# A change to a kernel

A Trainium2 kernel in raw Bass. Each change is traced through the code before it is run; then its result is given, and at the end why.

## The inputs

The reference program's inputs, by name, type and shape:

~~~text
L0_attn_x: float32 [8, 1024, 128]
L0_attn_qkv_w: float32 [128, 384]
L0_attn_qkv_b: float32 [384]
L0_attn_gate_w: float32 [128, 128]
L0_attn_gate_b: float32 [128]
L0_attn_ln_g: float32 [128]
L0_attn_ln_b: float32 [128]
L0_ffn_router_w: float32 [8, 128]
L0_ffn_router_b: float32 [8]
L0_ffn_temperature: float32 [1]
L0_ffn_wg: float32 [8, 128, 256]
L0_ffn_wp: float32 [8, 128, 256]
L0_ffn_wo: float32 [8, 256, 128]
~~~

## The kernel

This version passes the check below. Parts that the changes do not touch are left out, as marked.

~~~python
from contextlib import ExitStack
import concourse.bass as bass
from concourse import mybir
F32 = mybir.dt.float32
F32R = mybir.dt.float32r
BF16 = mybir.dt.bfloat16
I32 = mybir.dt.int32
U32 = mybir.dt.uint32
ALU = mybir.AluOpType
ACT = mybir.ActivationFunctionType
AX_X = mybir.AxisListType.X
LN_EPS = 1e-5
DEN_EPS = 1e-6
# ... lines 14 to 17 left out
def sparse_block_kernel(nc, x, qkv_w, qkv_b, gate_w, gate_b, ln_g, ln_b,
                        router_w, router_b, temperature, wg, wp, wo, out):
    P = nc.NUM_PARTITIONS
    B, T, D = x.shape
    E, _, FF = wg.shape
    C = T // P
    NT = B * C
    G = 4
    GW = G * P
    NG = NT // G
    GB = C // G
    D1 = D + 1
# ... lines 30 to 33 left out
    W = 2 * P
# ... lines 35 to 38 left out
    NE = PAIRS + SINGLES
    MIXED = NE - FULL
    NB = 19
# ... lines 42 to 47 left out
    BASE, Z = slice(0, D), slice(D, 2 * D)
    GATE_UP, TOKEN, GATE_LOW, SLOT_UP = range(2 * D, 2 * D + 4)
    ROW_UP, ROW = 2 * D + 2, 2 * D + 4
# ... lines 51 to 53 left out
    W_EXPERT = DOWN.stop
# ... lines 55 to 62 left out
    def width(n):
        return 1 + (listed(n) < PAIRS)
    def tiles_before(n):
        return sum(width(m) for m in range(n))
# ... lines 67 to 70 left out
    GONE_LAST, GONE_BUT_LAST = gone_after(NE - 1), gone_after(NE - 1 - NB)
    assert all((gone_after(n), gone_after(n - NB)) == (GONE_LAST, GONE_BUT_LAST) for n in range(NE - AHEAD, NE))
    with ExitStack() as ctx:
# ... lines 74 to 79 left out
        rows = sb("rows", [P, NT, ROW])
        with ExitStack() as late:
            def last_use(name, shape, dt=F32):
                return late.enter_context(nc.sbuf_tensor(name, shape, dt))
            with nc.sbuf_tensor("w_plain", [P, 2, 4 * FF], F32) as w_plain:
                pass
            w_now = last_use("w_now", [P, 2, 4 * FF], F32R)
            lead_row = last_use("lead_row", [P, LEAD, 2, ROW])
            with nc.sbuf_tensor("xT_plain", [P, 2, W], F32) as xT_plain:
                pass
            xT_high = last_use("xT_high", [P, 2, W], F32R)
        with nc.sbuf_tensor("z_split", [P, NT, P], F32R) as z_split:
            pass
        zT = sb("zT", [P, NT, P])
        ident = sb("ident", [P, P])
# ... lines 95 to 98 left out
        with nc.sbuf_tensor("w_high", [P, 4 * D], F32R) as w_high:
            pass
        w_raw = sb("w_raw", [P, 4 * D])
        w_in = sb("w_in", [P, 4 * D])
        with nc.sbuf_tensor("w_low", [P, 4 * D], F32R) as w_low:
            pass
        w_sum = sb("w_sum", [P, 4 * D])
        bias_row = sb("bias_row", [P, 4 * D])
# ... lines 107 to 109 left out
        rw_raw = sb("rw_raw", [E, D])
# ... lines 111 to 118 left out
        w_lv = sb("w_lv", [P, E + D])
        with nc.sbuf_tensor("w_split", [P, E, W_EXPERT], F32R) as w_split:
            pass
        with nc.sbuf_tensor("w_first", [P, E * W_EXPERT - NT * LV], F32), nc.sbuf_tensor("lv", [P, NT, LV], F32) as lv:
# ... lines 123 to 216 left out
        with ExitStack() as early:
# ... lines 218 to 228 left out
            state = first("state", [P, C, D1])
            den = first("den", [P, G])
            rden = first("rden", [P, G])
        xT_low = sb("xT_low", [P, 2, W], F32R)
        relu = sb("relu", [P, 2, FB * W])
        hT = sb("hT", [P, 3, FB, W])
        w_whole = sb("w_whole", [P, E, 2 * FF])
        psum = ctx.enter_context(nc.psum_tensor("psum", [P, 8, 512], F32))
# ... lines 237 to 241 left out
        (stat_step, var_ready, sqrt_out, scale_ready, z_act, z_dve, z_pool, zT_ready, zT_act, zT_dve, base_done) = steps(
            "stat_step var_ready sqrt_out scale_ready z_act z_dve z_pool zT_ready zT_act zT_dve base_done")
        lv_ready = [sem(f"lv_ready{g}") for g in range(NG)]
        (v_biased, w_lv_ready, lv_act, lv_dve) = steps("v_biased w_lv_ready lv_act lv_dve")
        ew_loaded = [sem(f"ew_loaded{e}") for e in range(E)]
        (route_dve, route_act, route_pe) = steps("route_dve route_act route_pe")
        (projections_rounded, projections_divided, z_rounded, z_divided) = steps(
            "projections_rounded projections_divided z_rounded z_divided")
        (g_ready, k_ready, q_ready, th_done, kg_done, ek_done, eq_done, kp_done, qp_done) = steps(
            "g_ready k_ready q_ready th_done kg_done ek_done eq_done kp_done qp_done")
        (a_ready, a_masked, kt_ready, kt_saved, s_ready, s_saved, o_ready, den_step, row_done,
         o_chunk, chunk_step) = steps(
            "a_ready a_masked kt_ready kt_saved s_ready s_saved o_ready den_step row_done "
            "o_chunk chunk_step")
        (whole_loaded, w_rounded, w_divided, class_counted, pack_ready, gate_step, gates_summed, gates_inverted) = steps(
            "whole_loaded w_rounded w_divided class_counted pack_ready gate_step gates_summed gates_inverted")
        row_in = [sem(f"row_in{q}") for q in range(NB)]
        row_out = [sem(f"row_out{q}") for q in range(NB)]
        (row_turned, xT_rounded, xT_ready, w_copied, g_up, u_up, relu_done, h_done, wo_done,
         y_saved, landed) = steps(
            "row_turned xT_rounded xT_ready w_copied g_up u_up relu_done h_done wo_done y_saved landed")
        WQ, WK, WG, WV = (slice(i * D, (i + 1) * D) for i in range(4))
        REST = slice(0, 3 * D)
# ... lines 265 to 269 left out
        assert all(n > FREED_BY[e] for n, e in SPLIT_AFTER.items()) and FREED_BY[E - 1] == NG - 1
        BLOCKS = [(0, C), (C, 2 * C)] + [(t0, t0 + 2 * C) for t0 in range(2 * C, NT, 2 * C)]
# ... lines 272 to 282 left out
        assert all(sorted(sum(lines, ())) == list(range(NG)) for lines in (
# ... lines 284 to 292 left out
        PLACED_STEP = CLASS_STEP + 2
        SLOTS_STEP = PLACED_STEP + 3
        WIDE_STEP = SLOTS_STEP + 9
        TABLES_STEP = WIDE_STEP + 46
        ROUTE_BANK = 2
        COUNT = slice(K * NT, K * NT + K2)
# ... lines 299 to 304 stand in the diff
        def z_high(n):
            return group(n % 2, z_split)
        def z_low(n):
            return group(n, z_split)
        def bank_q(n):
            return 1 if n <= EARLY else 2
        PE_COL_MAX, PE_COL_SPREAD, PE_COL_SUM = 1, 2, 3
        PE_COUNTS = PE_COL_SUM + SINKHORN_ITERS
        PE_CLASSES = PE_COUNTS + 1
        PE_SLOTS = PE_CLASSES + 1
        PE_WIDE = PE_SLOTS + 1
        def states_before(n):
# ... lines 317 to 322 stand in the diff
            at = 2 * ((n - LEAD) % NB)
            return rows[:, at:at + 2, :]
        def pack_reader(engine):
            packs = {}
            def expert(a, i):
                at = listed(a * NE + i)
                k = a * NPACK + at // PACK
                if k not in packs:
                    _, (packs[k],) = nc.values_load_multi_w_load_instructions(
                        packed_no[:, k:k + 1], engines=[engine], min_val=0, max_val=E ** PACK - 1, bass_reorder=False,
                        skip_runtime_bounds_check_because="eight class numbers below 8 in base 8")
                return (packs[k] >> (3 * (at % PACK))) & (E - 1)
            return expert
        block = ctx.enter_context(nc.Block())
        @block.sync
        def _(sp):
            for b in range(B):
                sp.dma_start(rows[:, b * C:(b + 1) * C, BASE], x_view[b]).then_inc(x_in[b], 16)
            def load_expert(e):
                sp.dma_start(w_expert[:, e, LOW][:, 0:FF], wg[e]).then_inc(ew_loaded[e], 16)
                sp.dma_start(w_expert[:, e, LOW][:, FF:2 * FF], wp[e]).then_inc(ew_loaded[e], 16)
                sp.dma_start(w_expert[:, e, DOWN].rearrange("p (b d) -> p b d", b=FB),
                             wo[e].rearrange("(b p) d -> p b d", p=P)).then_inc(ew_loaded[e], 16)
            load_expert(0)
            sp.wait_ge(const_ready, NCONST)
            sp.dma_start(by_lower.rearrange("(n p) r -> p n r", p=P),
                         blank[:].unsqueeze(1).to_broadcast([P, 2 * (NBLOCK + 1), ROW])).then_inc(lower_cleared, 16)
            sp.dma_start(by_upper.rearrange("(n p) r -> p n r", p=P),
                         blank[:, 0:ROW_UP].unsqueeze(1).to_broadcast([P, 2 * (NBLOCK + 1), ROW_UP])).then_inc(upper_cleared, 16)
            def load_row(n, source, columns):
                q, tiles = n % NB, width(n)
                if n >= NB:
                    sp.wait_ge(row_out[q], gone_after(n - NB))
                first = sp.value_load(row_tile[:, n // NE, listed(n):listed(n) + 1], min_val=0, max_val=2 * NBLOCK)
                if n == 0:
                    sp.wait_ge(q_ready, NG - 1)
                if n < LEAD:
                    sp.wait_ge(scattered, sp.value_load(lead_need[:, n:n + 1], min_val=16 * SOON, max_val=16 * NT))
                if n == LEAD:
                    sp.wait_ge(scattered, 16 * NT)
                if NE <= n < NE + FULL:
                    most = sp.value_load(need_no[:, n - NE:n - NE + 1], min_val=1, max_val=NE - AHEAD)
                    last = sp.value_load(need_last[:, n - NE:n - NE + 1], min_val=GONE_BUT_LAST, max_val=GONE_LAST)
                    sp.wait_ge(landed, most)
                    for m in range(NE - AHEAD, NE):
                        sp.wait_ge(row_out[m % NB], last)
                if n == NE + FULL:
                    sp.wait_ge(landed, NE - AHEAD)
                    for m in range(NE - AHEAD, NE):
                        sp.wait_ge(row_out[m % NB], GONE_LAST)
                sp.dma_start(row(n)[:, 0:tiles, 0:columns],
                             source.rearrange("(t p) r -> p t r", p=P)[:, bass.ds(first, tiles), :]).then_inc(row_in[q], 16)
            for e in range(1, E - 1):
                sp.wait_ge(o_ready, FREED_BY[e] + 1)
                load_expert(e)
            sp.wait_ge(route_dve, TABLES_STEP)
            for n in range(LEAD):
# ... lines 380 to 386 stand in the diff
                if n == FRONT + 2:
                    load_expert(E - 1)
                load_row(n, by_lower, ROW)
            for n in range(NE, 2 * NE):
                load_row(n, by_upper, ROW_UP)
            for n in range(2 * NE - NB, 2 * NE):
                sp.wait_ge(row_out[n % NB], gone_after(n))
        @block.gpsimd
        def _(pool):
            pool.memset(ones[:], 1.0).then_inc(const_ready, 1)
            pool.memset(ident[:], 0.0).then_inc(const_ready, 1)
# ... lines 398 to 401 left out
            pool.memset(tile_h[:], float(W)).then_inc(const_ready, 1)
# ... lines 403 to 409 left out
            count_up(rows[:, :, TOKEN].bitcast(U32), [[P, NT]], 0, 1)
# ... lines 411 to 413 left out
            pool.affine_select(out=ident[:], in_=ident[:], compare_op=ALU.not_equal, fill=1.0, base=0,
# ... lines 415 to 433 left out
            def normalise(g):
                pool.wait_ge(scale_ready, block_of[g] + 1)
                for t in range(g * G, (g + 1) * G):
                    last = pool.tensor_scalar(rows[:, t, Z], rows[:, t, BASE], rs[:, 1, t:t + 1], z_off[:, t:t + 1],
                                              ALU.mult, ALU.add)
                last.then_inc(z_pool, 1)
# ... lines 440 to 478 left out
            for n in range(NG):
                for t in range(n * G, (n + 1) * G):
                    last = pool.tensor_scalar(rows[:, t, BASE], rows[:, t, BASE], r1p[:, t:t + 1],
                                              base_off[:, t:t + 1], ALU.mult, ALU.add)
                last.then_inc(base_done, 1)
# ... lines 484 to 488 left out
            pool.wait_ge(route_dve, RANKED_STEP)
# ... lines 490 to 504 left out
            pool.tensor_tensor(rows[:, :, GATE_LOW], first_low, gate_scale, ALU.mult)
            gate(pool.tensor_tensor(rows[:, :, GATE_UP], second_low, gate_scale, ALU.mult))
            pool.wait_ge(lower_cleared, 16)
            pool.wait_ge(route_dve, SLOTS_STEP)
            for n in range(NG):
                for t in range(n * G, (n + 1) * G):
                    if t == SOON:
                        pool.wait_ge(scattered, 16 * SOON)
                    pool.wait_ge(row_done, t + 1)
                    pool.indirect_dma_start(by_lower, bass.IndirectOffsetOnAxis(ap=slot_u[:, t:t + 1], axis=0),
                                            rows[:, t, :], None)\
                        .then_inc(scattered, 16)
            last_upper = pool.to_reg(NBLOCK * W - 1)
            last_token = pool.to_reg(NTOK - 1)
            pool.wait_ge(upper_cleared, 16)
            for n in range(NE):
                q = n % NB
                for k in range(width(n)):
                    pool.wait_ge(y_saved, tiles_before(n) + k + 1)
                    pool.indirect_dma_start(by_upper, bass.IndirectOffsetOnAxis(
                        ap=row(n)[:, k, SLOT_UP:SLOT_UP + 1].bitcast(U32), axis=0),
                        row(n)[:, k, 0:ROW_UP], None, bounds_check=last_upper, oob_is_err=False)\
                        .then_inc(row_out[q], 16)
                if n >= AHEAD:
                    pool.wait_ge(row_out[(n - AHEAD) % NB], gone_after(n - AHEAD))
                    pool.sem_inc(landed, 1)
            for n in range(NE, 2 * NE):
                q = n % NB
                for k in range(width(n)):
                    pool.wait_ge(y_saved, tiles_before(n) + k + 1)
                    pool.indirect_dma_start(out_rows, bass.IndirectOffsetOnAxis(
                        ap=row(n)[:, k, TOKEN:TOKEN + 1].bitcast(U32), axis=0),
                        row(n)[:, k, BASE], None, bounds_check=last_token, oob_is_err=False)\
                        .then_inc(row_out[q], 16)
        @block.scalar
        def _(act):
# ... lines 541 to 545 left out
            act.dma_start(w_raw[:, WV], qkv_w[:, 2 * D:3 * D]).then_inc(v_loaded, 16)
            act.dma_start(bias_row[:, WV], qkv_b[2 * D:3 * D].partition_broadcast(P)).then_inc(v_loaded, 16)
# ... lines 548 to 556 left out
            act.activation(rden[:, 0:1], ones[:, 0:1], ACT.Sqrt)
            def normalise(g):
                act.wait_ge(scale_ready, block_of[g] + 1)
                for t in range(g * G, (g + 1) * G):
                    last = act.activation(rows[:, t, Z], rows[:, t, BASE], ACT.Identity,
                                          bias=z_off[:, t:t + 1], scale=rs[:, 1, t:t + 1])
                last.then_inc(z_act, 1)
            def save_lv(g):
                act.wait_ge(lv_ready[g], 1)
                act.activation(lv[:, g * G:(g + 1) * G, 0:E + D].rearrange("p (b k) x -> p b k x", b=2),
                               psum[:, lv_bank[g]:lv_bank[g] + 2, 0:2 * (E + D)].rearrange("p b (k x) -> p b k x", k=2),
                               ACT.Copy).then_inc(lv_act, 1)
            root(0)
            act.dma_start(w_raw[:, 0:2 * D], qkv_w[:, 0:2 * D]).then_inc(w_loaded, 16)
            act.dma_start(w_raw[:, WG], gate_w).then_inc(w_loaded, 16)
            normalise(0)
            act.dma_start(bias_row[:, 0:2 * D], qkv_b[0:2 * D].partition_broadcast(P)).then_inc(w_loaded, 16)
# ... lines 574 to 586 left out
            act.activation(w_sum[:, REST], psum[:, 7, REST], ACT.Copy).then_inc(w_sum_saved, 1)
# ... lines 588 to 616 left out
            def exp_query(n):
                act.wait_ge(q_ready, n + 1)
                if n > 0:
                    act.wait_ge(qp_done, n)
# ... lines 621 to 628 left out
            def save_kt(n):
# ... lines 630 to 632 left out
                act.activation(ktok[:], psum[:, 3, :].rearrange("p (g t) -> p g t", g=G), ACT.Copy)\
                   .then_inc(kt_saved, 1)
            def save_state(n, c):
# ... lines 636 to 639 left out
                if b > 0:
                    act.wait_ge(o_ready, GB * (b - 1) + (1 if cb + 1 < G else 2))
                act.activation(state[:, cb + 1, :], psum[:, 5, 0:D1], ACT.Copy).then_inc(s_saved, 1)
            def round_expert(e):
                act.wait_ge(ew_loaded[e], 48)
                act.activation(w_split[:, e, HIGH], w_expert[:, e, LOW], ACT.Copy).then_inc(w_rounded, 1)
            def round_z(n):
                act.wait_ge(q_ready, n - 1)
                act.activation(z_high(n), group(n), ACT.Copy).then_inc(z_rounded, 1)
            tanh_gate(0)
            act.wait_ge(route_dve, SHIFTED)
# ... lines 651 to 654 left out
            act.wait_ge(route_dve, COL_SHIFTED)
# ... lines 656 to 658 left out
            act.activation(w_high[:, REST], w_in[:, REST], ACT.Copy).then_inc(projections_rounded, 1)
# ... lines 660 to 675 left out
            save_state(1, 2)
            save_kt(2)
            save_state(2, 0)
            save_state(2, 1)
            save_state(2, 2)
            exp_key(3)
# ... lines 682 to 700 stand in the diff
                save_state(n, 3)
                if n in SPLIT_AFTER:
# ... lines 703 to 710 stand in the diff
                if width(n) == 1:
                    act.activation(w_plain[:, n % 2, 0:2 * FF], w_whole[:, bass.ds(number, 1), :].rearrange("p a f -> p (a f)"),
                                   ACT.Copy).then_inc(w_copied, 1)
                else:
                    act.activation(w_now[:, n % 2, :], w_split[:, bass.ds(number, 1), 0:4 * FF].rearrange("p a f -> p (a f)"),
                                   ACT.Copy).then_inc(w_copied, 1)
            def round_xT(n):
                if width(n) == 1:
                    return
# ... lines 720 to 726 stand in the diff
                if width(n) == 1:
                    act.wait_ge(u_up, n + 1)
                    act.activation(relu[:, n % 2, 0:FF], psum[:, 2 * (n % 2), 0:FF], ACT.Relu).then_inc(relu_done, 1)
                else:
                    act.wait_ge(g_up, n + 1)
# ... lines 732 to 740 stand in the diff
                round_xT(n0 + 1)
                for i in range(-2, NE - 1):
                    n = n0 + i
                    if a == 0 and i == FRONT + 12:
                        round_expert(E - 1)
                    if i + 2 < NE:
                        save_relu(n + 2)
                    if i + 4 < NE:
                        if n + 4 == FIRST_PASS.index(PAIRS):
                            act.wait_ge(whole_loaded, 32)
                        copy_weights(n + 4, expert(a, i + 4))
                        round_xT(n + 4)
                    elif a == 0 and i + 4 < NE + 2:
                        act.wait_ge(w_divided, E)
                        copy_weights(n + 4, expert(1, i + 4 - NE))
        @block.vector
        def _(dve):
# ... lines 758 to 767 left out
            def router_weights():
# ... lines 769 to 771 left out
                rw_link(dve.reciprocal(rtemp[:], temp_c[:]))
# ... lines 773 to 779 left out
            def value_weights():
                dve.wait_ge(v_biased, 1)
                dve.wait_ge(w_summed, 1)
                dve.tensor_tensor(w_lv[:, E:E + D], bias_row[:, WV], psum[:, 1, 0:D], ALU.add).then_inc(w_lv_ready, 1)
            stat_count, stat_put, stat_link = chain_on(stat_step)
            def batch_stats(b):
                dve.wait_ge(x_in[b], 16)
                for t in range(b * C, (b + 1) * C):
                    last = dve.bn_stats(stats[:, t, :], rows[:, t, BASE])
                stat_put(last)
            def block_variances(k):
                ts = slice(*BLOCKS[k])
                dve.wait_ge(stat_step, stat_count[0])
                stat_put(dve.tensor_tensor(m_sum[:, ts, :], stats[:, ts, 1:3], stats[:, ts, 4:6], ALU.add))
                stat_link(dve.tensor_tensor(m_dif[:, ts], stats[:, ts, 1], stats[:, ts, 4], ALU.subtract))
                stat_link(dve.scalar_tensor_tensor(m_dif2[:, ts], m_dif[:, ts], 0.25, m_dif[:, ts], ALU.mult, ALU.mult))
                stat_link(dve.scalar_tensor_tensor(var[:, ts], m_sum[:, ts, 1], 1.0 / D, m_dif2[:, ts],
                                                   ALU.mult, ALU.add))
                dve.tensor_scalar(va[:, 0, ts], var[:, ts], LN_EPS, None, ALU.add)
                dve.tensor_scalar(va[:, 1, ts], var[:, ts], 1.0 + LN_EPS, LN_EPS * LN_EPS, ALU.mult, ALU.add)\
                   .then_inc(var_ready, 1)
            def block_scales(k):
                ts = slice(*BLOCKS[k])
                dve.wait_ge(sqrt_out, k + 1)
                stat_link(dve.reciprocal(rs[:, :, ts], sq[:, :, ts]))
                dve.scalar_tensor_tensor(z_off[:, ts], m_sum[:, ts, 0], -0.5, rs[:, 1, ts], ALU.mult, ALU.mult)\
# ... lines 806 to 810 left out
            def save_lv(g):
                dve.wait_ge(lv_ready[g], 1)
                dve.tensor_copy(lv[:, g * G:(g + 1) * G, 0:E + D].rearrange("p (b k) x -> p b k x", b=2),
                                psum[:, lv_bank[g]:lv_bank[g] + 2, 0:2 * (E + D)]
                                .rearrange("p b (k x) -> p b k x", k=2)).then_inc(lv_dve, 1)
            def normalise(g):
                dve.wait_ge(scale_ready, block_of[g] + 1)
                for t in range(g * G, (g + 1) * G):
                    last = dve.tensor_scalar(rows[:, t, Z], rows[:, t, BASE], rs[:, 1, t:t + 1], z_off[:, t:t + 1],
                                             ALU.mult, ALU.add)
                last.then_inc(z_dve, 1)
            chain, step, link = chain_on(route_dve)
            def over_e(a):
                return a.unsqueeze(2).to_broadcast([P, NT, E])
            def by_batch(a):
                return a.rearrange("p (b c) e -> p b c e", c=C)
            def over_c(a):
                return a.rearrange("p (b e) -> p b e", e=E).unsqueeze(2).to_broadcast([P, B, C, E])
# ... lines 829 to 836 left out
            def query(n):
                dve.wait_ge(eq_done, n + 1)
                if n >= 2:
                    dve.wait_ge(o_ready, n - 1)
                dve.scalar_tensor_tensor(qp[:, n % 2].rearrange("p g t -> p (g t)"), eq[:], 1.0, psum[:, bank_q(n), :],
                                         ALU.min, ALU.max).then_inc(qp_done, 1)
# ... lines 843 to 852 left out
            def mask(n):
                dve.wait_ge(a_ready, n + 1)
                dve.tensor_tensor(scores[:, n % 2], psum[:, 4, :].rearrange("p (g t) -> p g t", g=G),
                                  causal[:].unsqueeze(1).to_broadcast([P, G, P]), ALU.mult).then_inc(a_masked, 1)
            def finish(n):
                dve.wait_ge(o_ready, n + 1)
                o = psum[:, 6:8, 0:2 * D1].rearrange("p b (k x) -> p b k x", x=D1)
                dve.tensor_scalar(den[:].rearrange("p (b k) -> p b k", b=2).unsqueeze(3), o[:, :, :, D:D1],
                                  DEN_EPS, None, ALU.add).then_inc(den_step, 1)
                dve.wait_ge(den_step, 2 * n + 1)
                dve.reciprocal(rden[:], den[:]).then_inc(den_step, 1)
                dve.wait_ge(den_step, 2 * n + 2)
                dve.wait_ge(base_done, n + 1)
                for t in range(G):
# ... lines 867 to 874 stand in the diff
                dve.reciprocal(rden[:, c:c + 1], den[:, c:c + 1]).then_inc(chunk_step, 1)
                dve.wait_ge(chunk_step, 2 * c + 2)
                dve.wait_ge(base_done, NG)
                acc = rows[:, (NG - 1) * G + c, BASE]
                dve.scalar_tensor_tensor(acc, o[:, 0:D], rden[:, c:c + 1], acc, ALU.mult, ALU.add)\
                   .then_inc(row_done, 1)
            def shift_rows(b0, b1):
                ts = slice(b0 * C, b1 * C)
                part = rA[:, ts, :]
                over_part = [P, (b1 - b0) * C, E]
                link(dve.tensor_tensor(score[:, ts, :], lv[:, ts, 0:E],
                                       root2[:, ts].unsqueeze(2).to_broadcast(over_part), ALU.mult))
                link(dve.tensor_tensor(part, score[:, ts, :], rbt[:].unsqueeze(1).to_broadcast(over_part), ALU.add))
                link(dve.tensor_reduce(t64[:, ts], part, AX_X, ALU.max))
                link(dve.tensor_tensor(part, part, t64[:, ts].unsqueeze(2).to_broadcast(over_part), ALU.subtract))
                assert b1 < B or chain[0] == SHIFTED
                bs = slice(b0 * E, b1 * E)
                link(dve.tensor_reduce(by_b_e(v64[:, bs]), by_batch(part).rearrange("p b c e -> p b e c"), AX_X, ALU.max))
                assert b1 < B or chain[0] == TOKEN_MAX
            def spread_maxima():
# ... lines 895 to 898 left out
                link(dve.reciprocal(u64[:], t64[:]))
                link(dve.tensor_scalar(diag[:], ident[0:NT, 0:NT], cmax[:], None, ALU.mult))
# ... lines 901 to 910 left out
            def column_factors(s):
                dve.wait_ge(route_pe, PE_COL_SUM + s)
                link(dve.reciprocal(v64[:], psum[:, ROUTE_BANK, 0:NT]))
            def row_factors():
                link(dve.tensor_tensor(by_batch(rC[:]), by_batch(rB[:]), over_c(v64[:]), ALU.mult))
                link(dve.tensor_reduce(t64[:], rC[:], AX_X, ALU.add))
                link(dve.reciprocal(u64[:], t64[:]))
            ranks = rank[:].unsqueeze(1).to_broadcast([P, NT, E])
            ranks_h = rank_h[:].unsqueeze(1).to_broadcast([P, NT, E])
# ... lines 920 to 932 left out
            def members():
# ... lines 934 to 939 left out
                link(dve.tensor_tensor(member[:], cls[:].unsqueeze(2).to_broadcast([P, 2, K, NT]),
                                       class_no[:].unsqueeze(1).unsqueeze(3).to_broadcast([P, 2, K, NT]),
# ... lines 942 to 947 left out
            def class_bounds():
                dve.wait_ge(route_pe, PE_CLASSES)
                link(dve.tensor_scalar(class_sum[:], psum[0:K2, ROUTE_BANK, COUNT][:, 0:1], float(W - 1), None, ALU.add))
                link(dve.tensor_scalar(class_tiles[:], class_sum[:], W.bit_length() - 1, None, ALU.arith_shift_right))
# ... lines 952 to 956 left out
            def invert_gates():
                dve.wait_ge(gates_summed, 1)
                dve.reciprocal(gate_scale, gate_scale).then_inc(gates_inverted, 1)
            def slots():
# ... lines 961 to 968 left out
                link(dve.tensor_copy(rows[:, :, SLOT_UP].bitcast(U32), slot[:, 1, :]))
# ... lines 970 to 1029 left out
            finish(0)
# ... lines 1031 to 1040 left out
            finish(1)
# ... lines 1042 to 1045 left out
            def pair_bounds():
                link(dve.tensor_scalar(pair_sum[:], class_sum[:], -float(P), None, ALU.add))
                link(dve.tensor_scalar(pair_no[:], pair_sum[:], W.bit_length() - 1, None, ALU.arith_shift_right))
# ... lines 1049 to 1052 left out
                link(dve.tensor_scalar(soon_no[:], soon_sum[:], W.bit_length() - 1, None, ALU.arith_shift_right))
# ... lines 1054 to 1057 left out
            def save_bounds():
                dve.wait_ge(o_ready, EARLY + 1)
# ... lines 1060 to 1062 left out
            entry_full, entry_mixed = slice(0, FULL), slice(FULL, NE)
            def over_entries(values, count):
                return values.unsqueeze(2).to_broadcast([1, 2, count, values.shape[2]])
            def over_classes(values, classes):
                return values.unsqueeze(1).unsqueeze(3).to_broadcast([1, 2, values.shape[1], classes])
# ... lines 1068 to 1089 left out
            def lead_parts():
                link(dve.tensor_tensor(lead_part[:], in_later[:, 0, 0:LEAD], soon_more[:].unsqueeze(1)
                                       .to_broadcast([1, LEAD, K - 1]), ALU.mult))
                link(dve.tensor_reduce(lead_sum[:], lead_part[:], AX_X, ALU.add))
            def pair_tiles():
                link(dve.tensor_reduce(pair_sum_s, pair_part, AX_X, ALU.add))
                link(dve.scalar_tensor_tensor(tile_f, pair_sum_s, 2.0, tile_at[:].unsqueeze(1).to_broadcast([1, 2, NE]),
                                              ALU.mult, ALU.add))
            def need_parts():
                link(dve.tensor_tensor(pair_part[:, 0, entry_full], in_later[:, 1, entry_full],
                                       pair_len[:].unsqueeze(1).to_broadcast([1, FULL, K - 1]), ALU.mult))
            def single_classes():
# ... lines 1102 to 1110 left out
            def single_tiles():
# ... lines 1112 to 1115 left out
            def single_changes():
# ... lines 1117 to 1122 left out
            def single_places():
# ... lines 1124 to 1128 left out
            def row_tiles():
                step(dve.tensor_copy(row_tile[:], tile_f))
                step(dve.tensor_scalar(need_first[:], need[:], pair_end[:, 0:1], float(FRONT), ALU.add, ALU.max))
                link(dve.tensor_tensor(shifted, entry_cls.rearrange("o a (r k) -> o (a r) k", k=PACK),
                                       powers[:].unsqueeze(1).to_broadcast([1, 2 * NPACK, PACK]), ALU.mult))
            def entry_numbers():
                step(dve.tensor_scalar(need_no[:], need_first[:], float(MIXED), float(NE - AHEAD), ALU.add, ALU.min))
                step(dve.tensor_scalar(last_part[:], need_first[:], float(NE - AHEAD - MIXED),
                                       float(GONE_LAST - GONE_BUT_LAST), ALU.is_gt, ALU.mult))
                link(dve.tensor_reduce(packed[:], shifted, AX_X, ALU.add))
                step(dve.tensor_scalar(need_last[:], last_part[:], float(GONE_BUT_LAST), None, ALU.add))
                link(dve.tensor_copy(packed_no[:], packed[:]))
                assert chain[0] == TABLES_STEP, chain[0] - TABLES_STEP
            def divide_expert(e):
# ... lines 1143 to 1154 stand in the diff
                if n == EARLY:
                    pair_bounds()
                    divide_projections()
                if n + 1 < NG:
                    gate_key(n + 1)
                    if SPLIT <= n + 2 < NG:
                        divide_z(n + 2)
# ... lines 1162 to 1170 left out
            for c in range(G):
                finish_last(c)
            def rest_xT(n):
                if width(n) == 1:
                    dve.wait_ge(row_turned, n + 1)
                    if n >= 2:
                        dve.wait_ge(u_up, n - 1)
# ... lines 1178 to 1184 stand in the diff
                dve.wait_ge(u_up, n + 1)
                if n >= 3:
                    dve.wait_ge(wo_done, n - 2)
                if width(n) == 1:
                    dve.tensor_tensor(hT[:, n % 3, :, 0:P], relu[:, n % 2, 0:FF].rearrange("p (f t) -> p f t", f=FB),
                                      psum[:, 2 * (n % 2), FF:2 * FF].rearrange("p (f t) -> p f t", f=FB), ALU.mult)\
# ... lines 1191 to 1194 left out
            def save_y(n):
                dve.wait_ge(wo_done, n + 1)
                by = (GATE_LOW, GATE_UP)[n // NE]
                for k in range(width(n)):
                    target = row(n)[:, k, BASE]
                    dve.scalar_tensor_tensor(target, psum[:, 4 + n % 2, k * D:(k + 1) * D],
                                             row(n)[:, k, by:by + 1], target, ALU.mult, ALU.add)\
                       .then_inc(y_saved, 1)
            for a in range(2):
                n0 = a * NE
                rest_xT(n0)
                rest_xT(n0 + 1)
                for i in range(-2, NE - 1):
                    n = n0 + i
# ... lines 1209 to 1217 left out
        def _(pe):
            pe.wait_ge(rw_loaded, 16 * 3)
            pe.wait_ge(const_ready, NCONST)
            pe.transpose(psum[:, 3, 0:E], rw_raw[:], ident[0:E, 0:E]).then_inc(rw_pe, 1)
# ... lines 1222 to 1231 left out
            def turn_z(g):
                if g in ACT_Z:
                    pe.wait_ge(z_act, ACT_Z.index(g) + 1)
                elif g in DVE_Z:
# ... lines 1236 to 1240 left out
                for t in range(G):
                    last = pe.transpose(psum[:, turn_bank[g], t * P:(t + 1) * P], rows[:, g * G + t, Z], ident[:])
                last.then_inc(zT_ready, 1)
            def logits_values(g):
# ... lines 1245 to 1247 left out
                for t in range(G):
                    last = pe.matmul(psum[:, lv_bank[g] + t // 2, (t % 2) * (E + D):(t % 2 + 1) * (E + D)],
                                     zT[:, g * G + t, :], w_lv[:], start=True, stop=True)
                last.then_inc(lv_ready[g], 1)
# ... lines 1252 to 1256 left out
            pe.matmul(psum[:, 1, 0:D], b_wide[:], w_raw[:, WV], start=True, stop=False)
            pe.matmul(psum[:, 1, 0:D], minus[:], w_in[:, WV], start=False, stop=True).then_inc(w_summed, 1)
# ... lines 1259 to 1295 left out
            def project(n, what):
# ... lines 1297 to 1310 left out
                if what == "k":
                    if n > EARLY + 1:
                        pe.wait_ge(kg_done, n)
                    elif n > 0:
                        pe.wait_ge(qp_done, n)
                    product(psum[:, 1, :], WK).then_inc(k_ready, 1)
                if what == "q":
                    if n <= EARLY:
                        pe.wait_ge(kg_done, n + 1)
                    elif n == EARLY + 1:
                        pe.wait_ge(route_dve, PLACED_STEP)
                    else:
                        pe.wait_ge(qp_done, n)
                    product(psum[:, bank_q(n), :], WQ).then_inc(q_ready, 1)
            def out_chunk(n, c):
                b, cb = n // GB, G * (n % GB) + c
                if c == 0:
                    pe.wait_ge(a_masked, n + 1)
                    if n > 0:
                        pe.wait_ge(row_done, n * G)
                if n == NG - 1:
                    o = psum[:, LAST_BANKS[c], 0:D1]
                else:
                    o = psum[:, 6 + c // 2, (c % 2) * D1:(c % 2 + 1) * D1]
                last = pe.matmul(o, scores[:, n % 2, c, :], lv[:, n * G + c, V1], start=True, stop=(cb == 0))
                if cb > 0:
                    pe.wait_ge(s_saved, (C - 1) * b + cb)
# ... lines 1338 to 1343 stand in the diff
                b, cb = n // GB, G * (n % GB) + c
                if c == 0:
                    pe.wait_ge(kt_saved, n + 1)
                if cb < C - 1:
                    if b > 0 or cb > 0:
                        pe.wait_ge(s_saved, (C - 1) * b + cb)
                    pe.matmul(psum[:, 5, 0:D1], ktok[:, c, :], lv[:, n * G + c, V1],
                              start=(cb == 0), stop=True, skip_group_check=True).then_inc(s_ready, 1)
            def route_maxima():
                pe.wait_ge(route_dve, TOKEN_MAX)
                pe.transpose(psum[0:NT, ROUTE_BANK, 0:P], v64[:], ident[:]).then_inc(route_pe, 1)
            def route_spread():
                pe.wait_ge(route_dve, DIAG)
                pe.matmul(psum[:, ROUTE_BANK, 0:NT], ones[0:NT, :], diag[:], start=True, stop=True)\
                  .then_inc(route_pe, 1)
            def route_sums(s):
                pe.wait_ge(route_dve, col_summed(s))
                target = psum[:, ROUTE_BANK, 0:NT].rearrange("p (b e) -> p b e", e=E)
                weighted = rC[:].rearrange("p (b c) e -> p b c e", c=C)
                for c in range(C):
                    last = pe.matmul(target, ones[:], weighted[:, :, c, :], start=(c == 0), stop=(c == C - 1))
                last.then_inc(route_pe, 1)
            def route_counts():
                pe.wait_ge(route_dve, MEMBER_STEP)
                for a in range(2):
                    for k in range(K):
                        at = COUNT.start + a * K + k
                        last = pe.matmul(psum[0:NT, ROUTE_BANK, at:at + 1], member[:, a, k, :], ones_h[:, 0:1],
                                         start=True, stop=True)
                last.then_inc(route_pe, 1)
            def route_totals():
                pe.wait_ge(route_dve, TILE_SUM_STEP)
# ... lines 1376 to 1379 left out
            def route_places():
                pe.wait_ge(route_dve, CLASS_STEP)
                pe.wait_ge(a_masked, EARLY)
                for a, bank in PLACES:
# ... lines 1384 to 1389 left out
                    last = pe.matmul(place.rearrange("p (k t) -> p k t", t=NT), tile_h[:],
                                     class_before[:, a * K:(a + 1) * K].unsqueeze(2).to_broadcast([K2, K, NT]),
                                     start=False, stop=True)
                last.then_inc(route_pe, 1)
            def route_wide():
                pe.wait_ge(route_dve, WIDE_STEP)
                pe.matmul(psum[:, 7, WIDE], ones_h[0:K2, :], wide[:].rearrange("q w a k -> q (w a k)"),
                          start=True, stop=True).then_inc(route_pe, 1)
            def score(n):
                pe.wait_ge(kp_done, n + 1)
                pe.wait_ge(qp_done, n + 1)
                if n == EARLY:
                    pe.wait_ge(route_dve, PLACED_STEP)
                if n > 0:
                    pe.wait_ge(a_masked, n)
                for c in range(G):
                    last = pe.matmul(psum[:, 4, c * P:(c + 1) * P], kp[:, n % 2, c, :], qp[:, n % 2, c, :],
                                     start=True, stop=True)
                last.then_inc(a_ready, 1)
            def turn_key(n):
                if n > 0:
                    pe.wait_ge(kt_saved, n)
# ... lines 1412 to 1417 stand in the diff
            route_maxima()
            project(0, "q")
            route_spread()
            project(1, "g")
            project(1, "k")
            route_sums(0)
# ... lines 1424 to 1460 left out
            for n in range(EARLY, NG):
                ahead = n + 1 < NG
                if ahead:
                    project(n + 1, "g")
                score(n)
                turn_key(n)
                if not ahead:
# ... lines 1468 to 1473 stand in the diff
                project(n + 1, "q")
                add_state(n, 1)
                out_chunk(n, 0)
                out_chunk(n, 1)
                add_state(n, 2)
                if n == EARLY:
                    route_wide()
# ... lines 1481 to 1502 stand in the diff
                            at = half * FF + f * P
                            last = pe.matmul(psum[:, 2 * (n % 2), at:at + P], w_plain[:, n % 2, at:at + P],
                                             xT_plain[:, n % 2, 0:P], start=True, stop=True)
                        last.then_inc(signal, 1)
                    return
                x_high, x_low = xT_high[:, n % 2, :], xT_low[:, n % 2, :]
                for half, signal in enumerate((g_up, u_up)):
                    for f in range(FB):
                        at = half * FF + f * P
                        high, low = w_now[:, n % 2, at:at + P], w_now[:, n % 2, 2 * FF + at:2 * FF + at + P]
                        target = psum[:, 2 * (n % 2) + half, f * W:(f + 1) * W]
                        pe.matmul(target, high, x_high, start=True, stop=False)
                        pe.matmul(target, high, x_low, start=False, stop=False)
                        last = pe.matmul(target, low, x_high, start=False, stop=True)
                    last.then_inc(signal, 1)
            def down(n, number):
# ... lines 1519 to 1521 left out
                if n == 0:
                    pe.wait_ge(row_done, NT)
                w_down = w_expert[:, :, DOWN]
                for k in range(width(n)):
                    for f in range(FB):
                        weights = w_down[:, bass.ds(number, 1), f * D:(f + 1) * D].rearrange("p a d -> p (a d)")
                        last = pe.matmul(psum[:, 4 + n % 2, k * D:(k + 1) * D], hT[:, n % 3, f, k * P:(k + 1) * P],
                                         weights, start=(f == 0), stop=(f == FB - 1))
                last.then_inc(wo_done, 1)
            for e in range(E - 1):
                pe.wait_ge(ew_loaded[e], 48)
            pe.wait_ge(route_dve, TABLES_STEP)
            expert = pack_reader(mybir.EngineType.PE)
            for a in range(2):
# ... lines 1536 to 1543 stand in the diff
                        up(n + 2)
                    if 0 <= i + 1 < NE:
                        down(n + 1, expert(a, i + 1))
                    if i + 4 < NE:
                        turn_row(n + 4)
_INS = ["L0_attn_x", "L0_attn_qkv_w", "L0_attn_qkv_b", "L0_attn_gate_w", "L0_attn_gate_b", "L0_attn_ln_g",
        "L0_attn_ln_b", "L0_ffn_router_w", "L0_ffn_router_b", "L0_ffn_temperature", "L0_ffn_wg", "L0_ffn_wp",
# ... lines 1551 to 1566 left out
~~~

## The check

Each version is built for the chip and then run in the instruction-level simulator with its race detector on. The run must end, and the outputs must be finite and agree with the reference within bounds. A version can fail by a data race, a semaphore race, a deadlock, NaN or inf, wrong values, a read of memory that it has not written, or a refusal by the build. The simulator fills memory that was never written with NaN and refuses most reads of bytes that still belong to an earlier tile.

## Change 1, to the kernel above

~~~diff
--- before.py
+++ after.py
@@ -299,6 +299,7 @@
         SOON_COUNT = slice(K * NT + K2, K * NT + K2 + 1)
         WIDE = slice(464, 464 + 6 * (K + 1))
         LAST_BANKS = (6, 7, 3, 4)
+        FIRST_BANKS = (2, 5)
         PLACES = [(0, ROUTE_BANK), (1, 4)]
         def group(n, of=zT):
             return of[:, n * G:(n + 1) * G, :].rearrange("p g t -> p (g t)")
@@ -317,6 +318,10 @@
             return (C - 1) * (n // GB) + G * (n % GB)
         def turn_of(n):
             return n // NB + 1
+        def turned_to(n):
+            if n < 2:
+                return psum[:, FIRST_BANKS[n], 0:W]
+            return psum[:, 6 + n % 2, 0:W]
         def row(n):
             if n < LEAD:
                 return lead_row[:, n]
@@ -380,7 +385,7 @@
                 load_row(n, by_lower, ROW)
             for n in range(LEAD, NE):
                 if n == LEAD + 4:
-                    sp.wait_ge(o_chunk, G)
+                    sp.wait_ge(o_chunk, G + 1)
                     sp.dma_start(w_whole[:, :, 0:FF], wg.rearrange("e p f -> p e f")).then_inc(whole_loaded, 16)
                 if n == LEAD + 6:
                     sp.dma_start(w_whole[:, :, FF:2 * FF], wp.rearrange("e p f -> p e f")).then_inc(whole_loaded, 16)
@@ -682,19 +687,34 @@
             relu_key(3)
             exp_query(3)
             save_state(2, 3)
+            def copy_first(half):
+                part = slice(half * 2 * FF, (half + 1) * 2 * FF)
+                last = act.activation(w_now[:, 0, part],
+                                      w_split[:, bass.ds(first_expert, 1), part].rearrange("p a f -> p (a f)"), ACT.Copy)
+                if half == 1:
+                    last.then_inc(w_copied, 1)
             for n in range(EARLY, NG):
                 ahead = n + 1 < NG
                 if ahead:
                     tanh_gate(n + 1)
                 save_kt(n)
+                if not ahead:
+                    act.wait_ge(route_dve, TABLES_STEP)
+                    expert = pack_reader(mybir.EngineType.Activation)
+                    first_expert = expert(0, 0)
+                    act.wait_ge(w_divided, E - 1)
                 if SPLIT <= n + 2 < NG:
                     round_z(n + 2)
                 save_state(n, 0)
                 if ahead:
                     exp_query(n + 1)
+                else:
+                    copy_first(0)
                 save_state(n, 1)
                 if ahead:
                     exp_key(n + 1)
+                else:
+                    copy_first(1)
                 save_state(n, 2)
                 if ahead:
                     relu_key(n + 1)
@@ -703,8 +723,6 @@
                     round_expert(SPLIT_AFTER[n])
                 if n == NG - 2:
                     round_expert(E - 2)
-            act.wait_ge(route_dve, TABLES_STEP)
-            expert = pack_reader(mybir.EngineType.Activation)
             def copy_weights(n, number):
                 if n >= 2:
                     act.wait_ge(u_up, n - 1)
@@ -720,7 +738,7 @@
                 act.wait_ge(row_turned, n + 1)
                 if n >= 2:
                     act.wait_ge(u_up, n - 1)
-                act.activation(xT_high[:, n % 2], psum[:, 6 + n % 2, 0:W], ACT.Copy).then_inc(xT_rounded, 1)
+                act.activation(xT_high[:, n % 2], turned_to(n), ACT.Copy).then_inc(xT_rounded, 1)
             def save_relu(n):
                 if n >= 2:
                     act.wait_ge(h_done, n - 1)
@@ -732,9 +750,6 @@
                     act.activation(relu[:, n % 2], psum[:, 2 * (n % 2), :], ACT.Relu).then_inc(relu_done, 1)
             for a in range(2):
                 n0 = a * NE
-                if a == 0:
-                    act.wait_ge(w_divided, E - 1)
-                    copy_weights(0, expert(0, 0))
                 round_xT(n0)
                 if a == 0:
                     copy_weights(1, expert(0, 1))
@@ -867,8 +882,25 @@
                     acc = rows[:, n * G + t, BASE]
                     dve.scalar_tensor_tensor(acc, o[:, t // 2, t % 2, 0:D], rden[:, t:t + 1], acc,
                                              ALU.mult, ALU.add).then_inc(row_done, 1)
+            def finish_half(h):
+                n = NG - 2
+                if h == 0:
+                    dve.wait_ge(o_chunk, 1)
+                else:
+                    dve.wait_ge(o_ready, n + 1)
+                ts = slice(2 * h, 2 * h + 2)
+                o = psum[:, 6 + h, 0:2 * D1].rearrange("p (k x) -> p k x", x=D1)
+                dve.tensor_scalar(den[:, ts].unsqueeze(2), o[:, :, D:D1], DEN_EPS, None, ALU.add).then_inc(den_step, 1)
+                dve.wait_ge(den_step, 2 * (n + h) + 1)
+                dve.reciprocal(rden[:, ts], den[:, ts]).then_inc(den_step, 1)
+                dve.wait_ge(den_step, 2 * (n + h) + 2)
+                dve.wait_ge(base_done, n + 1)
+                for t in range(2 * h, 2 * h + 2):
+                    acc = rows[:, n * G + t, BASE]
+                    dve.scalar_tensor_tensor(acc, o[:, t % 2, 0:D], rden[:, t:t + 1], acc,
+                                             ALU.mult, ALU.add).then_inc(row_done, 1)
             def finish_last(c):
-                dve.wait_ge(o_chunk, c + 1)
+                dve.wait_ge(o_chunk, c + 2)
                 o = psum[:, LAST_BANKS[c], 0:D1]
                 dve.tensor_scalar(den[:, c:c + 1], o[:, D:D1], DEN_EPS, None, ALU.add).then_inc(chunk_step, 1)
                 dve.wait_ge(chunk_step, 2 * c + 1)
@@ -1143,12 +1175,18 @@
                 dve.wait_ge(w_rounded, e + 1)
                 dve.tensor_tensor(w_split[:, e, LOW], w_expert[:, e, LOW], w_split[:, e, HIGH].bitcast(F32), ALU.subtract)\
                    .then_inc(w_divided, 1)
+            def tables_end():
+                row_tiles()
+                entry_numbers()
             BEFORE_QUERY = {6: soon_ends, 8: lead_parts, 10: need_parts, 12: lead_waits, 13: need_sums}
             BEFORE_KEY = {4: class_lengths, 5: later_classes, 6: pair_parts, 7: pair_classes, 8: pair_tiles,
-                          9: single_classes, 10: single_tiles, 11: single_changes, 12: single_places, 13: row_tiles,
-                          14: entry_numbers}
+                          9: single_classes, 10: single_tiles, 11: single_changes, 12: single_places, 13: tables_end,
+                          14: lambda: finish_half(0)}
             for n in range(EARLY, NG):
-                finish(n - 1)
+                if n < NG - 1:
+                    finish(n - 1)
+                else:
+                    finish_half(1)
                 if n == EARLY + 1:
                     save_bounds()
                 mask(n)
@@ -1178,7 +1216,7 @@
                     dve.tensor_copy(xT_plain[:, n % 2, 0:P], psum[:, 6 + n % 2, 0:P]).then_inc(xT_ready, 1)
                     return
                 dve.wait_ge(xT_rounded, pairs_before(n) + 1)
-                dve.tensor_tensor(xT_low[:, n % 2], psum[:, 6 + n % 2, 0:W], xT_high[:, n % 2].bitcast(F32),
+                dve.tensor_tensor(xT_low[:, n % 2], turned_to(n), xT_high[:, n % 2].bitcast(F32),
                                   ALU.subtract).then_inc(xT_ready, 1)
             def product(n):
                 dve.wait_ge(relu_done, n + 1)
@@ -1338,6 +1376,8 @@
                     last = pe.matmul(o, qp[:, n % 2, c, :], state[:, cb, :], start=False, stop=True)
                 if n == NG - 1:
                     last.then_inc(o_chunk, 1)
+                elif n == NG - 2 and c == 1:
+                    last.then_inc(o_chunk, 1)
                 elif c == G - 1:
                     last.then_inc(o_ready, 1)
             def add_state(n, c):
@@ -1412,6 +1452,15 @@
                 for c in range(G):
                     last = pe.transpose(psum[:, 3, c * P:(c + 1) * P], kp[:, n % 2, c, :], ident[:])
                 last.then_inc(kt_ready, 1)
+            def turn_row(n):
+                pe.wait_ge(row_in[n % NB], 16 * turn_of(n))
+                if n >= 2:
+                    pe.wait_ge(xT_ready, n - 1)
+                else:
+                    pe.wait_ge(qp_done, NG)
+                for k in range(width(n)):
+                    last = pe.transpose(turned_to(n)[:, k * P:(k + 1) * P], row(n)[:, k, Z], ident[:])
+                last.then_inc(row_turned, 1)
             pe.wait_ge(w_step, 6)
             project(0, "g")
             project(0, "k")
@@ -1468,6 +1517,8 @@
                     for c in range(G):
                         add_state(n, c)
                         out_chunk(n, c)
+                    turn_row(0)
+                    turn_row(1)
                     continue
                 project(n + 1, "k")
                 add_state(n, 0)
@@ -1481,22 +1532,13 @@
                 out_chunk(n, 2)
                 add_state(n, 3)
                 out_chunk(n, 3)
-            def turn_row(n):
-                pe.wait_ge(row_in[n % NB], 16 * turn_of(n))
-                if n >= 2:
-                    pe.wait_ge(xT_ready, n - 1)
-                else:
-                    pe.wait_ge(row_done, NT - G + n + 1)
-                for k in range(width(n)):
-                    last = pe.transpose(psum[:, 6 + n % 2, k * P:(k + 1) * P], row(n)[:, k, Z], ident[:])
-                last.then_inc(row_turned, 1)
             def up(n):
                 pe.wait_ge(w_copied, n + 1)
                 pe.wait_ge(xT_ready, n + 1)
                 if n >= 2:
                     pe.wait_ge(h_done, n - 1)
-                if n == 1:
-                    pe.wait_ge(row_done, NT - 1)
+                if n < 2:
+                    pe.wait_ge(row_done, NT - 2 + n)
                 if width(n) == 1:
                     for half, signal in enumerate((g_up, u_up)):
                         for f in range(FB):
@@ -1536,8 +1578,9 @@
                 n0 = a * NE
                 if a == 1:
                     pe.wait_ge(ew_loaded[E - 1], 48)
-                turn_row(n0)
-                turn_row(n0 + 1)
+                if a == 1:
+                    turn_row(n0)
+                    turn_row(n0 + 1)
                 for i in range(-2, NE - 1):
                     n = n0 + i
                     if i + 2 < NE:
~~~

### Trace

1. Hunks in order.
 - `FIRST_BANKS = (2, 5)` and `turned_to(n)`: entries 0 and 1 turn into banks 2 and 5, later ones into 6 and 7.
 - SP: the `w_whole` wait becomes `o_chunk >= G + 1`.
 - ACT: `copy_first` writes `w_now[:, 0]` in two halves inside iteration NG-1. The `TABLES_STEP` wait, `pack_reader` and the `w_divided` wait move there. `round_xT` reads `turned_to`, and the old copy 0 is removed.
 - DVE: `finish_half` is added, `finish_last` waits `c + 2`, `tables_end` runs at 13, and `finish_half(0)` at 14. `rest_xT` reads `turned_to`.
 - PE: an extra `o_chunk` increment at (NG-2, 1); `turn_row` moves up and waits `qp_done`; `up` waits `row_done`; the calls for entries 0 and 1 move into the last group.

2. Sizes. `v64` is transposed into `psum[0:NT]` and `ident[0:NT, 0:NT]` is used, and the table keys end at 14 under `n + 1 < NG`; this fits NT = 64, G = 4, NG = 16. W = 256; the relu copy from a 512-wide bank gives FB = 2, FF = 256.

3. `o_chunk` count. (14, 1) gives 1; group 15 gives 2, 3, 4, 5. `finish_last(c)` waits 2..5. SP waits 5 = G+1, all last matmuls. The `elif` for c = 1 does not take the `o_ready` increment, which stays at c = 3, so `o_ready` still reaches 15. PE alone increments, and the Trainium skill's TensorE page says matmuls complete in program order.

4. `den_step` and `row_done`. `finish(13)` ends at 28. `finish_half(0)` waits 29 and 30, `finish_half(1)` waits 31 and 32, matching two increments each. `row_done`: 56, then 58, then 60. `out_chunk(15, 0)` waits `n * G` = 60, so banks 6 and 7 are both read. Shapes: `den[:, ts].unsqueeze(2)` is [P,2,1], as is `o[:, :, D:D1]`; each op has at most one PSUM input.

5. Could `finish_half(0)` collide on a bank? Chunks 0 and 1 write bank 6; chunks 2 and 3 use `6 + c // 2` = 7. DVE reads bank 6 only after `o_chunk >= 1`, while PE writes 7. `finish_half(1)` reads 7 after `o_ready >= 15`. Disjoint.

6. Could `finish_half(0)` stall everything? DVE is in iteration 14, before key(15). PE needs, to reach (14, 1), among others: `project(15, "k")` with `kg_done >= 15`; `score(14)` with `kp_done >= 15`, from key(14) in DVE iteration 13; `add_state(14, 0)` with `kt_saved >= 15`, from `save_kt(14)`; `project(15, "q")` with `qp_done >= 15`, from query(14) in DVE iteration 13; `a_masked >= 15`, from mask(14) earlier in this iteration; `row_done >= 56`, from `finish(13)` at its start; and `s_saved` through `save_state(14, 0)`. ACT reaches that save without key(15). No cycle among the printed waits.

7. `tables_end`. Is anything lost by joining `row_tiles` and `entry_numbers`? `need_no` reads `need_first`, two instructions back. `stat_put` only increments, while a link also waits on the chain, after it issues. The link for `shifted` therefore covers `need_first`. The same link covers `shifted` before `packed` reads it, and `packed` is itself a link, ahead of `packed_no`; the order and count to `TABLES_STEP` are unchanged.

8. `copy_first` and aliasing. `w_now` is in `late`, closed before `z_split` and `zT` are allocated, so they share bytes. Slot 0 is 4*FF = 1024 floats, that is groups 0 and 1, exactly where `z_high(n)` = `group(n % 2, z_split)` lies. Does PE still read it? Its last readers are the projections of 15. ACT ran `exp_query(15)`, waiting `q_ready >= 16`, and then `save_state(15, 0)`, whose input comes from a later PE matmul. All projections are finished, and any divide of z(15) preceded them. Closed.

9. Source of the copy. `w_divided >= E - 1` covers the experts 0 to E-2 as before. `round_expert(E - 2)` is issued in ACT iteration 14, ahead of the wait in 15. Where DVE calls `divide_expert(E - 2)` is left out; a printed cycle does not exist, since the DVE loop's iteration 15 needs only `o_ready` 15 and `a_ready` 16, both reachable before ACT's new wait. `TABLES_STEP` is reached in DVE iteration 13. The first half carries no increment, the second does; the skill calls ScalarE strict FIFO. `w_copied` reaches 1, and entry 1 then makes it 2. Entry 0 is a pair since the first single is at `n + 4` or later, so the F32R path is the right one.

10. `turn_row(0)`, bank 2. Users: q projections for n > EARLY, read by `exp_query` and by `query`. `query(15)` waits `eq_done`, so `qp_done >= 16` orders both readers. The routing uses of bank 2 end before `PLACED_STEP`, on which q of EARLY+1 waits.

11. `turn_row(1)`, bank 5. The last state product is c = 2, since c = 3 has cb = C-1. `out_chunk(15, 3)` waits `s_saved` at (C-1)*b + C-1 with b = B-1, which is every save. PE passes this before `turn_row(1)`, so ACT has left bank 5.

12. Could `turn_row(0)` hang PE? `row_in[0]` needs SP's load, perhaps with `scattered` up to 16*NT. That needs `row_done` 64, from `finish_last`, from `o_chunk` 5. All those matmuls stand before `turn_row(0)` on PE. ACT's saves are not behind `row_turned`. No cycle.

13. Later bank reuse. `up(0)` writes 0 and 1 and waits `row_done >= 62`: finish of banks 6 and 7. Next `turn_row(2)` writes 6, `turn_row(3)` writes 7: both covered. `up(1)` writes 2 and 3: `xT_ready >= 2` frees 2, `row_done >= 63` frees 3. `down(0)` writes 4 after `row_done >= 64`; `down(1)` writes 5 after `xT_ready >= 2`.

14. `xT_high` is written after `row_turned >= 1`, after all projections; `xT_low` is written by DVE after `finish_last(3)`, hence after `o_chunk` 5. The `w_whole` load follows `scattered >= 16 * NT`, so `den` and `rden` are finished too.

15. Weighing. The riskiest new access is the early write of `w_now[:, 0]` over `z_high`; `exp_query(15)`'s `q_ready` wait closes it. The residual doubt is the unseen place of `divide_expert(E - 2)`. Every traced count and bank agrees, so the forecast is that the version passes.

Verdict before the run: it passes the check (chance of passing: 86 in 100).

### Result

The version passed the check. It also gave the right result on a Trainium2 chip.

## Why change 1 passed

A near version failed with a data race:

~~~text
PsumBankConflict: PSUM bank conflict (core 0): Activation READ(psum) and the earlier PE WRITE(psum) both use PSUM bank 2, partitions 0-31, and nothing orders them: the earlier instruction is PE instruction #651 and engine Activation is only synchronized with PE instructions through #649.
Prior Instruction I-7128 :  PE Matmult out=[dt.float32@psum_set+1408:[[4096, 128], [1, 128]]] in=[dt.float32@ident_set:[[128, 128], [1, 128]], dt.float32@lead_row_set+908:[[3120, 128], [1, 128]]] start_tensor_calc=True stop_tensor_calc=True is_transpose=True tile_size=(128, 128) tile_position=(0, 0)  update:S[row_turned]++1
[cut]
~~~

From that version to this one:

~~~diff
--- before.py
+++ after.py
@@ -300,5 +300,5 @@
         WIDE = slice(464, 464 + 6 * (K + 1))
         LAST_BANKS = (6, 7, 3, 4)
-        FIRST_BANK = 2
+        FIRST_BANKS = (2, 5)
         PLACES = [(0, ROUTE_BANK), (1, 4)]
         def group(n, of=zT):
@@ -321,5 +321,5 @@
         def turned_to(n):
             if n < 2:
-                return psum[:, FIRST_BANK, n * W:(n + 1) * W]
+                return psum[:, FIRST_BANKS[n], 0:W]
             return psum[:, 6 + n % 2, 0:W]
         def row(n):
~~~

The easiest place to break is the pair of early turns. PE issues `turn_row(0)` and `turn_row(1)` back to back. For `n < 2` the second waits only on `row_in` and `qp_done`, neither of which says that entry 0's turned columns have been read. ACT may start `round_xT(0)` as soon as `row_turned` reaches 1, and DVE's `rest_xT(0)` reads the same columns afterwards.

What keeps this right is `FIRST_BANKS = (2, 5)` with `return psum[:, FIRST_BANKS[n], 0:W]`: entry 1 is written in bank 5 while bank 2 is read.

The near version used `psum[:, FIRST_BANK, n * W:(n + 1) * W]`, two disjoint halves of bank 2. Its message names a PE transpose at offset 1408 = 2 * 512 + 256 + 128, the second tile of entry 1, reading `lead_row` and raising `row_turned`. The message names the other side only as an Activation read of bank 2; `round_xT(0)` is the likely one. The deciding rule, from the message and the Trainium skill's PSUM page, is that two engines must be ordered per bank and 32-partition quadrant, even at disjoint columns.

Bank 5 is free by then: before `turn_row(1)`, PE's last `out_chunk` waits `s_saved` for every save out of it.

The trace in hindsight. Steps 10 and 11 decided it: they show banks 2 and 5 free of earlier readers. Neither step asks whether entry 1's write can meet entry 0's read, the risk the near run exposes, and step 15 names `w_now[:, 0]` as the riskiest access instead. The outcome is right but the closing is partial.

Step 9 is false where it says iteration 15 "needs only `o_ready` 15 and `a_ready` 16": `finish_half(1)` also waits `den_step` 31 and 32 and `base_done` 15.

Step 7 (how a link waits), step 9 (the place of `divide_expert(E - 2)`) and step 10 (the end of routing's use of bank 2) rested on left-out lines. The pass settles that the simulated run neither hung nor raced there, and the chip run gave the right result.

To carry over. When PSUM writes are moved earlier, check each new write against readers of its newly issued neighbour as well as the bank's former users. Disjoint columns of one bank do not separate a PE write from an unordered read by another engine.
